# A change to a kernel

A Trainium2 kernel in raw Bass. Each change is traced through the code before it is run; then its result is given, and at the end why.

## The inputs

From the reference program:

~~~python
kernel_name = 'mk_conv_seq_d2_conv_nchw512_5059f5'
~~~

The reference program's inputs, by name, type and shape:

~~~text
x: float32 [8, 512, 128, 128]
L0_conv_w_down: float32 [256, 2, 3, 3]
L0_conv_w_conv: float32 [8, 2]
L0_conv_w_up: float32 [512]
L1_conv_bias: float32 [512]
L1_conv_up_filter: float32 [12]
L1_conv_down_filter: float32 [12]
~~~

## The kernel

This version passes the check below. Parts that the changes do not touch are left out, as marked.

~~~python
from contextlib import ExitStack
import numpy as np
import concourse.bass as bass
from concourse import mybir
ALU = mybir.AluOpType
ACT = mybir.ActivationFunctionType
AX = mybir.AxisListType
F32 = mybir.dt.float32
P = 128
B, CH, H, W = 8, 512, 128, 128
C = CH // 2
CB = C // P
HO, WO = H // 2, W // 2
PX = HO * WO
TAPS = 2 * 3 * 3
K, N = 8, 2
KM_ITERS, EM_ITERS = 10, 10
EPS = 1e-6
FT = 12
UH, UW = 2 * H, 2 * W
SLOPE, GAIN = 0.2, 2.0 ** 0.5
QR = 16
NQ = HO // QR
IN_ROWS = 2 * QR + 1
V_ROWS = 9
T_ROWS = QR - V_ROWS
GR = P // B
G_PX = PX // GR
HALF = P // 2
T = 32
NT = P // T
UP_REACH = [(max(0, 2 * T * r - 5), min(UH, 2 * T * (r + 1) + 5)) for r in range(NT)]
DN_REACH = ((0, 67), (61, 128))
UNITS = B * CH // 2
LOWS = 4
def constants():
# ... lines 37 to 53 left out
    parts["lin"] = np.concatenate([lin, np.zeros((P - HO, H), np.float32)])
    assert (i0[1:-1] == np.repeat(np.arange(HO - 1), 2)).all() and f[0] == f[-1] == 0 and i0[-1] == HO - 1
    parts["lin_rest"] = np.broadcast_to(f[1:-1], (P, 2 * (WO - 1)))
    t = np.arange(FT)[None, :, None]
# ... lines 58 to 67 left out
def build(nc, x, w_down, w_conv, w_up, bias, up_filter, down_filter, consts, out):
    at = constants()[1]
    ctx = ExitStack()
    with ctx:
        def sb(name, shape, dt=F32):
            return ctx.enter_context(nc.sbuf_tensor(name, shape, dt))
        def sem(name):
            return ctx.enter_context(nc.semaphore(name))
        conv_dram = nc.dram_tensor("conv_dram", (B * C, PX), F32, kind="Internal").ap()
        mean_dram = nc.dram_tensor("mean_dram", (B, K, PX), F32, kind="Internal").ap()
        bank = [ctx.enter_context(nc.psum_tensor(f"bank{i}", [P, 512], F32)) for i in range(8)]
# ... lines 79 to 89 left out
        def const(name):
            a, b = at[name]
            return cst[:, a:b]
# ... lines 93 to 97 left out
        def convolution():
            with ExitStack() as own:
                def sb(name, shape, dt=F32):
                    return own.enter_context(nc.sbuf_tensor(name, shape, dt))
                def sem(name):
                    return own.enter_context(nc.semaphore(name))
# ... lines 104 to 115 left out
                UB = CB * NQ
                order = [(i, kh, kw) for i in range(2) for kh in (1, 0, 2) for kw in (1, 0, 2)]
                def conv_in(n, i, kh, kw, r0, r1):
                    c0 = (1, 0, 1)[kw]
                    return rows_in[n % 2][:, i, 2 * r0 + kh:2 * (r1 - 1) + kh + 1:2, c0:c0 + 2 * (63 if kw == 0 else 64) - 1:2]
                block = own.enter_context(nc.Block())
                @block.sync
                def _(sp):
                    sp.dma_start(cst[:], consts[:, 0:n_small]).then_inc(small_loaded, 16)
                    with nc.allow_non_contiguous_dma(reason="a few small weights"):
                        sp.dma_start(tap_w[:], w_down.rearrange("(b c) i h w -> c b (i h w)", b=CB)).then_inc(small_loaded, 16)
                    sp.dma_start(up_f[:], up_filter.rearrange("(o t) -> o t", o=1).to_broadcast([P, FT])).then_inc(small_loaded, 16)
                    sp.dma_start(down_f[:], down_filter.rearrange("(o t) -> o t", o=1).to_broadcast([P, FT])).then_inc(small_loaded, 16)
                    sp.dma_start(w_up_all[:], w_up.rearrange("(o t) -> o t", o=1).to_broadcast([P, CH])).then_inc(small_loaded, 16)
                    sp.dma_start(wc_all[:].rearrange("p k n -> p (k n)"), w_conv.rearrange("k n -> (k n)").rearrange("(o t) -> o t", o=1).to_broadcast([P, K * N])).then_inc(small_loaded, 16)
                    for b in range(B):
                        sp.dma_start(bias_all[:, b * CH:(b + 1) * CH], bias.rearrange("(o t) -> o t", o=1).to_broadcast([P, CH])).then_inc(small_loaded, 16)
                    sp.dma_start(taps[:], consts[:, n_small:n_small + 2 * FT * UH]).then_inc(taps_loaded, 16)
                    def load(b, n, wait):
                        cb, q = n // NQ, n % NQ
                        if wait is not None:
                            sp.wait_ge(v_done, wait)
                            sp.wait_ge(t_done, wait)
                        lo = 1 if q == 0 else 0
                        src = x[bass.ds(b, 1)] if not isinstance(b, int) else x[b:b + 1]
                        src = src.rearrange("o (b c i) h w -> (o b) c i h w", b=CB, i=2)[cb]
                        sp.dma_start(rows_in[n % 2][:, :, lo:, :],
                                     src[:, :, 2 * QR * q - 1 + lo:2 * QR * (q + 1), :]).then_inc(in_loaded[n % 2], 16)
                    for n in range(UB):
                        load(0, n, n - 1 if n >= 2 else None)
                    with sp.Fori(1, B) as b:
                        for n in range(UB):
                            load(b, n, UB * b + n - 1)
                @block.vector
                def _(v):
                    v.memset(ones[:], 1.0).then_inc(ready, 1)
                    v.wait_ge(small_loaded, 16 * (6 + B))
                    v.tensor_tensor(diag[:], ident[:, None, :].to_broadcast([P, CB * TAPS, P]),
                                    tap_w[:].rearrange("p b t -> p (b t)")[:, :, None].to_broadcast([P, CB * TAPS, P]),
                                    ALU.mult).then_inc(diag_ready, 1)
                    v.wait_ge(taps_loaded, 16)
                    v.tensor_scalar(up_f[:], up_f[:], 2.0, None, ALU.mult).then_inc(ready, 1)
                    v.wait_ge(ready, 2)
                    n = 2
                    for t in range(FT):
                        for mat, f, k in ((up_t[:], up_f, 0), (down_t[:].rearrange("p j o -> p (j o)"), down_f, 1)):
                            where = taps[:, (k * FT + t) * UH:(k * FT + t + 1) * UH]
                            if t == 0:
                                v.tensor_scalar(mat, where, f[:, t:t + 1], None, ALU.mult).then_inc(ready, 1)
                            else:
                                v.wait_ge(ready, n - 1)
                                v.scalar_tensor_tensor(out=mat, in0=where, scalar=f[:, t:t + 1], in1=mat,
                                                       op0=ALU.mult, op1=ALU.add).then_inc(ready, 1)
                            n += 1
                    def unit(b, n, first):
                        cb, q = n // NQ, n % NQ
                        v.wait_ge(in_loaded[n % 2], 16 * (n // 2 + 1) if first else (16 * (UB // 2)) * b + 16 * (n // 2 + 1))
                        if not (first and n < 2):
                            v.wait_ge(conv_stored[n % 2], 16 * (n // 2) if first else (16 * (UB // 2)) * b + 16 * (n // 2))
                        for s, (i, kh, kw) in enumerate(order):
                            r0 = 1 if (q == 0 and kh == 0) else 0
                            dst = conv[n % 2][:, r0:V_ROWS, (1 if kw == 0 else 0):]
                            w = tap_w[:, cb, (i * 3 + kh) * 3 + kw:(i * 3 + kh) * 3 + kw + 1]
                            src = conv_in(n, i, kh, kw, r0, V_ROWS)
                            last = s == TAPS - 1
                            if s == 0:
                                ins = v.tensor_scalar(dst, src, w, None, ALU.mult)
                            else:
                                v.wait_ge(vec_step, (TAPS - 1) * n + s if first else (TAPS - 1) * UB * b + ((TAPS - 1) * n + s))
                                ins = v.scalar_tensor_tensor(out=dst, in0=src, scalar=w, in1=dst, op0=ALU.mult, op1=ALU.add)
                            ins.then_inc(v_done if last else vec_step, 1)
                    for n in range(UB):
                        unit(0, n, True)
                    with v.Fori(1, B) as b:
                        for n in range(UB):
                            unit(b, n, False)
                @block.tensor
                def _(pe):
                    pe.wait_ge(diag_ready, 1)
                    def unit(b, n, first):
                        cb = n // NQ
                        pe.wait_ge(in_loaded[n % 2], 16 * (n // 2 + 1) if first else (16 * (UB // 2)) * b + 16 * (n // 2 + 1))
                        if not (first and n < 2):
                            pe.wait_ge(t_copied, n - 1 if first else UB * b + (n - 1))
                        acc = bank[n % 2][:, 0:T_ROWS * WO].rearrange("p (r w) -> p r w", r=T_ROWS)
                        for s, (i, kh, kw) in enumerate(order):
                            mm = pe.matmul(acc[:, :, (1 if kw == 0 else 0):],
                                           diag[:, cb * TAPS + (i * 3 + kh) * 3 + kw, :],
                                           conv_in(n, i, kh, kw, V_ROWS, QR), start=(s == 0), stop=(s == TAPS - 1),
                                           skip_group_check=True)
                        mm.then_inc(t_done, 1)
                    for n in range(UB):
                        unit(0, n, True)
                    with pe.Fori(1, B) as b:
                        for n in range(UB):
                            unit(b, n, False)
                @block.scalar
                def _(act):
                    def unit(b, n, first):
                        cb, q = n // NQ, n % NQ
                        act.wait_ge(t_done, n + 1 if first else UB * b + (n + 1))
                        if not (first and n < 2):
                            act.wait_ge(conv_stored[n % 2], 16 * (n // 2) if first else (16 * (UB // 2)) * b + 16 * (n // 2))
                        nc.scalar.activation(conv[n % 2][:, V_ROWS:, :].rearrange("p r w -> p (r w)"),
                                             bank[n % 2][:, 0:T_ROWS * WO], ACT.Copy).then_inc(t_copied, 1)
                        act.wait_ge(t_copied, n + 1 if first else UB * b + (n + 1))
                        act.wait_ge(v_done, n + 1 if first else UB * b + (n + 1))
                        rows = conv_dram[cb * P:(cb + 1) * P] if first else conv_dram[bass.ds(C * b + cb * P, P)]
                        act.dma_start(rows[:, q * QR * WO:(q + 1) * QR * WO],
                                      conv[n % 2][:].rearrange("p r w -> p (r w)")).then_inc(conv_stored[n % 2], 16)
                    for n in range(UB):
                        unit(0, n, True)
                    with act.Fori(1, B) as b:
                        for n in range(UB):
                            unit(b, n, False)
                    for i in range(2):
                        act.wait_ge(conv_stored[i], 16 * B * UB // 2)
        def clusters(soh, sohn):
            with ExitStack() as own:
                def sb(name, shape, dt=F32):
                    return own.enter_context(nc.sbuf_tensor(name, shape, dt))
                def sem(name):
                    return own.enter_context(nc.semaphore(name))
                NB = PX // P
# ... lines 240 to 270 left out
                step = sem("step")
# ... lines 272 to 290 left out
                ITERS = KM_ITERS + 1
                STEPS = 11
                block = own.enter_context(nc.Block())
                @block.sync
                def _(sp):
                    for cb in range(CB):
                        sp.dma_start(xx[:, cb, :], conv_dram[cb * P:(cb + 1) * P]).then_inc(xx_loaded, 16)
# ... lines 298 to 300 left out
                    def chain(ins):
                        nonlocal n
                        n += 1
                        ins.then_inc(step, 1)
                        v.wait_ge(step, n)
# ... lines 306 to 329 left out
                        def chain_r(ins):
                            nonlocal m
                            m += 1
                            ins.then_inc(step, 1)
                            v.wait_ge(step, r * STEPS + (base + m))
# ... lines 335 to 376 left out
                    chain(v.tensor_tensor(same[:], same[:], const("before").rearrange("p (k j) -> p k j", k=K), ALU.mult))
# ... lines 378 to 435 left out
                def _(act):
                    for t in range(NB * CB // 4):
                        cb, b0 = t % CB, 4 * (t // CB)
                        act.wait_ge(tr_ready, t + 1)
                        nc.scalar.activation(xs_t[:, b0:b0 + 4, cb * P:(cb + 1) * P],
                                             bank[4 + t % 4][:].rearrange("p (t c) -> p t c", t=4), ACT.Copy).then_inc(tr_copied, 1)
                    for t in range(8):
                        act.wait_ge(cl_mm, t + 1)
                        nc.scalar.activation(cl[:, t * 512:(t + 1) * 512], bank[t % 2][0:K, :], ACT.Copy).then_inc(cl_copied, 1)
                    act.wait_ge(cl_mean, 1)
                    nc.scalar.activation(xs[0:K, 0, :], cl[:], ACT.Square, bias=cl_neg[:, 0:1],
                                         accum_out=spread[:, 0:1]).then_inc(cl_spread, 1)
        def cluster_means(sohn):
            with ExitStack() as own:
                def sb(name, shape, dt=F32):
                    return own.enter_context(nc.sbuf_tensor(name, shape, dt))
                def sem(name):
                    return own.enter_context(nc.semaphore(name))
# ... lines 454 to 459 left out
                T = PX // 512
                block = own.enter_context(nc.Block())
                @block.sync
                def _(sp):
                    for b in range(B):
                        if b >= 2:
                            sp.wait_ge(cm_mm, T * (b - 1))
                        sp.dma_start(xb[b % 2][:], conv_dram[b * C:(b + 1) * C].rearrange("(j c) p -> c j p", j=CB)).then_inc(xb_loaded[b % 2], 16)
                @block.tensor
                def _(pe):
                    for b in range(B):
                        pe.wait_ge(xb_loaded[b % 2], 16 * (b // 2 + 1))
                        for t in range(T):
                            u = b * T + t
                            if u >= 4:
                                pe.wait_ge(cm_copied, u - 3)
                            for j in range(CB):
                                mm = pe.matmul(bank[u % 4][0:K, :], sohn[:, j, :], xb[b % 2][:, j, t * 512:(t + 1) * 512],
                                               start=(j == 0), stop=(j == CB - 1))
                            mm.then_inc(cm_mm, 1)
                @block.scalar
                def _(act):
                    for b in range(B):
                        if b >= 2:
                            act.wait_ge(cm_stored[b % 2], 16 * (b // 2))
                        for t in range(T):
                            u = b * T + t
                            act.wait_ge(cm_mm, u + 1)
                            nc.scalar.activation(cm[b % 2][:, t * 512:(t + 1) * 512], bank[u % 4][0:K, :], ACT.Copy).then_inc(cm_copied, 1)
                        act.wait_ge(cm_copied, T * (b + 1))
                        act.dma_start(mean_dram[b], cm[b % 2][:]).then_inc(cm_stored[b % 2], 16)
                    for i in range(2):
                        act.wait_ge(cm_stored[i], 16 * B // 2)
        def mixture(soh):
            with ExitStack() as own:
                def sb(name, shape, dt=F32):
                    return own.enter_context(nc.sbuf_tensor(name, shape, dt))
                def sem(name):
                    return own.enter_context(nc.semaphore(name))
                NK = N * K
# ... lines 500 to 548 left out
                def _(sp):
                    for b in range(B):
                        sp.dma_start(data[b * GR:(b + 1) * GR], mean_dram[b].rearrange("k (g p) -> g k p", g=GR)).then_inc(data_loaded, 16)
                @block.vector
                def _(v):
                    n = 0
                    def chain(ins, wait=True):
                        nonlocal n
                        n += 1
                        ins.then_inc(step, 1)
                        if wait:
                            v.wait_ge(step, n)
# ... lines 561 to 576 left out
                    PER = 1 + (NK - N) + 3 + N + 4 + 8
                    with v.Fori(0, EM_ITERS) as r:
                        m = 0
                        def chain_r(ins, wait=True):
                            nonlocal m
                            m += 1
                            ins.then_inc(step, 1)
                            if wait:
                                v.wait_ge(step, r * PER + (base + m))
# ... lines 586 to 609 left out
                        for i in range(N):
                            for src, o in ((data, 0), (data2, NK)):
                                for k in range(K):
                                    v.tensor_tensor_reduce(out=scrap[:, k + K * (i if o == 0 else 1 - i), :],
                                                           in0=src[:, k, :], in1=resp[:, i, :], scale=1.0, scalar=0.0,
                                                           op0=ALU.mult, op1=ALU.add, accum_out=sums[:, o + i * K + k:o + i * K + k + 1]).then_inc(partial, 1)
                                v.wait_ge(partial, r * (4 * K + 1) + (2 * i + (o > 0) + 1) * K)
# ... lines 617 to 655 left out
                def _(pe):
                    pe.wait_ge(data_loaded, 16 * B)
                    pe.matmul(bank[0][:, 0:K], const("first_of_batch"), data[:, :, 0], start=True, stop=True)
                    pe.matmul(bank[0][:, K:NK], const("last_of_batch"), data[:, :, G_PX - 1], start=True, stop=True)
                    pe.wait_ge(moments, 1)
                    pe.matmul(bank[1][:, 0:K], const("same_batch"), sums[:, 0:K], start=True, stop=True).then_inc(moments_mm, 1)
                    pe.wait_ge(moments, 2)
                    pe.matmul(bank[2][:, 0:K], const("same_batch"), sums[:, K:2 * K], start=True, stop=True).then_inc(moments_mm, 1)
                    with pe.Fori(0, EM_ITERS) as r:
                        pe.wait_ge(partial, r * (4 * K + 1) + (4 * K + 1))
                        pe.matmul(bank[3][:, 0:2 * NK + N], const("same_batch"), sums[:], start=True, stop=True).then_inc(total, 1)
                    pe.wait_ge(y_ready, 1)
                    pe.transpose(bank[4][0:K, 0:P], y[:], ident)
                    for j in range(CB):
                        mm = pe.transpose(bank[5][0:K, j * P:(j + 1) * P], soh[:, j, :], ident)
                    mm.then_inc(yt_mm, 1)
                    pe.wait_ge(yb_ready, 1)
                    for b in range(B):
                        if b >= 2:
                            pe.wait_ge(gate_used, b - 1)
                        pe.matmul(bank[b % 2][:, 0:C], y_b[:, b, :], soh_t[:], start=True, stop=True).then_inc(gate_mm, 1)
                @block.scalar
                def _(act):
                    with act.Fori(0, EM_ITERS) as r:
                        act.wait_ge(params, r + 1)
                        nc.scalar.activation(lvar[:], var[:], ACT.Ln).then_inc(logs, 1)
                        nc.scalar.activation(lwts[:], wts[:], ACT.Ln).then_inc(logs, 1)
                        for k in range(K):
                            for i in range(N):
                                nc.scalar.activation(sq[:, i * K + k, :], data[:, k, :], ACT.Square,
                                                     bias=mu_neg[:, i * K + k:i * K + k + 1]).then_inc(squared, 1)
                        act.wait_ge(shifted, r + 1)
                        nc.scalar.activation(resp[:], maha[:], ACT.Exp).then_inc(expd, 1)
                    act.wait_ge(z_ready, 1)
                    nc.scalar.activation(y[:], z[:], ACT.Exp, scale=-1.0).then_inc(e_ready, 1)
        def resample():
            with ExitStack() as own:
                def sb(name, shape, dt=F32):
                    return own.enter_context(nc.sbuf_tensor(name, shape, dt))
                def sem(name):
                    return own.enter_context(nc.semaphore(name))
                img = [sb(f"img{i}", [P, 2, 2, W]) for i in range(2)]
                low = sb("low", [P, LOWS, WO])
                low_v = sb("low_v", [P, LOWS, WO])
                low_d = sb("low_d", [P, LOWS, WO - 1])
                low_f = sb("low_f", [P, LOWS, WO - 1, 2])
                lift = [sb(f"lift{i}", [P, LOWS, W]) for i in range(2)]
                x_sum = [sb(f"x_sum{i}", [P, 2, 2, W]) for i in range(2)]
                up1 = [sb(f"up1_{i}", [P, 2, 2, UH]) for i in range(2)]
                slope_t = [[sb(f"slope_t{e}_{i}", [P, 2 * UW]) for i in range(2)] for e in range(2)]
                leaky = [sb(f"leaky{i}", [P, 2, 2, 2, UW]) for i in range(2)]
                dn1 = [sb(f"dn1_{i}", [P, 2, 2, 2, H]) for i in range(2)]
                res = [sb(f"res{i}", [P, 4, W]) for i in range(2)]
                img_loaded = [sem(f"img_loaded{i}") for i in range(2)]
                low_loaded = sem("low_loaded")
                res_stored = [sem(f"res_stored{i}") for i in range(2)]
                biased = sem("biased")
                b1_mm = sem("b1_mm")
                b1_out = sem("b1_out")
                lift_step = sem("lift_step")
                lifted = sem("lifted")
                x_summed = sem("x_summed")
                padded = sem("padded")
                up_step = sem("up_step")
                u1_out0 = sem("u1_out0")
                u1_out1 = sem("u1_out1")
                slope_out = sem("slope_out")
                leaky_out = sem("leaky_out")
                d1_mm = sem("d1_mm")
                d1_out = sem("d1_out")
                d2_mm = sem("d2_mm")
                res_ready = sem("res_ready")
                u1_acc = bank[0:2]
                u2_acc = (bank[2:4], bank[4:6])
                d1_acc = bank[6:8]
                d2_acc = bank[1]
                b1_acc = bank[7][:, 0:LOWS * WO]
                images = x.rearrange("b c h w -> h (b c) w")
                results = out.rearrange("b c h w -> h (b c) w")
                lows = conv_dram.rearrange("c (h w) -> h c w", h=HO)
                ITEMS = ((1, 0), (2, 0, 0), (2, 1, 1), (2, 0, 1), (2, 1, 0), (1, 1))
                STEPS = 2 * len(ITEMS)
                PAIRS = UNITS // 2
                FIRST, LAST = -2, PAIRS + 2
                STEP = 4
                PE_STEP = 2
                LOOP0, LOOP1 = STEP, PAIRS - STEP
                def schedule(eng, slot, step=STEP):
                    for u in range(FIRST, LOOP0):
                        slot(u, 0, u)
                    with eng.Fori(LOOP0 // step, LOOP1 // step) as r:
                        for m in range(step):
                            slot(None, r, m)
                    for u in range(LOOP1, LAST + 1):
                        slot(u, 0, u)
                def has(u, lag):
                    return u is None or 0 <= u - lag < PAIRS
                def after(u, n):
                    return u is None or u >= n
                def cnt(u, r, m, k, per=1, of=1, step=STEP):
                    if u is not None:
                        return (u + k) // of * per
                    return r * (step // of * per) + (m + k) // of * per
                block = own.enter_context(nc.Block())
                @block.sync
                def _(sp):
                    def load_low(u, r, m):
                        g = cnt(u, r, m, 4, per=2)
                        done = cnt(u, r, m, 4, of=2)
                        if u is None:
                            g, done = sp.snap(g), sp.snap(done)
                        if after(u, -2):
                            sp.wait_ge(b1_mm, done)
                        sp.dma_start(low[0:HO], lows[:, bass.ds(g, LOWS), :] if u is None else lows[:, g:g + LOWS, :]).then_inc(low_loaded, 16)
                    def load_img(u, r, m):
                        p = m % 2
                        g = cnt(u, r, m, 2, per=4)
                        used = cnt(u, r, m, 1)
                        if u is None:
                            g, used = sp.snap(g), sp.snap(used)
                        if after(u, 0):
                            sp.wait_ge(x_summed, used)
                        sp.dma_start(img[p][:].rearrange("p e i w -> p (e i) w"),
                                     images[:, bass.ds(g, 4), :] if u is None else images[:, g:g + 4, :]).then_inc(img_loaded[p], 16)
                    def store(u, r, m):
                        p = (m - 3) % 2
                        g = (u - 3) * 4 if u is not None else sp.snap(r * (4 * STEP) + (m - 3) * 4)
                        sp.wait_ge(res_ready, cnt(u, r, m, -2))
                        sp.dma_start(results[:, bass.ds(g, 4), :] if u is None else results[:, g:g + 4, :], res[p][:]).then_inc(res_stored[p], 16)
                    def slot(u, r, m):
                        if has(u, -2):
                            load_img(u, r, m)
                        if m % 2 == 0 and has(u, -4):
                            load_low(u, r, m)
                        if has(u, 3):
                            store(u, r, m)
                    slot(-4, 0, -4)
                    schedule(sp, slot)
                    for i in range(2):
                        sp.wait_ge(res_stored[i], 16 * PAIRS // 2)
                @block.gpsimd
                def _(pool):
                    pool.wait_ge(small_loaded, 16)
                    weights = const("lin_rest").rearrange("p (w t) -> p w t", t=2)[:, None].to_broadcast([P, LOWS, WO - 1, 2])
                    def add_bias(u, r, m):
                        p = (m + 1) % 2
                        pool.wait_ge(img_loaded[p], cnt(u, r, m, 1 + 2, per=16, of=2))
                        g = cnt(u, r, m, 1, per=4)
                        bg = bias_all[:, bass.ds(g, 4)] if u is None else bias_all[:, g:g + 4]
                        pix = img[p][:].rearrange("p e i w -> p (e i) w")
                        nc.gpsimd.tensor_tensor(pix, pix, bg[:, :, None].to_broadcast([P, 4, W]), ALU.add).then_inc(biased, 1)
                    def widen(u, r, m):
                        dst = lift[(m // 2 + 1) % 2]
                        if after(u, 2):
                            pool.wait_ge(x_summed, cnt(u, r, m, 0))
                        pool.wait_ge(b1_out, cnt(u, r, m, 4, of=2))
                        nc.gpsimd.tensor_tensor(low_d[:], low_v[:, :, 1:WO], low_v[:, :, 0:WO - 1], ALU.subtract).then_inc(lift_step, 1)
                        nc.gpsimd.tensor_copy(dst[:, :, 0:W:W - 1], low_v[:, :, 0:WO:WO - 1]).then_inc(lift_step, 1)
                        pool.wait_ge(lift_step, cnt(u, r, m, 2, per=3, of=2) + 1)
                        nc.gpsimd.tensor_tensor(low_f[:], low_d[:, :, :, None].to_broadcast([P, LOWS, WO - 1, 2]), weights,
                                                ALU.mult).then_inc(lift_step, 1)
                        pool.wait_ge(lift_step, cnt(u, r, m, 2, per=3, of=2) + 3)
                        nc.gpsimd.tensor_tensor(dst[:, :, 1:W - 1].rearrange("p c (w t) -> p c w t", t=2), low_f[:],
                                                low_v[:, :, 0:WO - 1, None].to_broadcast([P, LOWS, WO - 1, 2]), ALU.add).then_inc(lifted, 1)
                    def slot(u, r, m):
                        if has(u, -1):
                            add_bias(u, r, m)
                        if m % 2 == 0 and has(u, -2):
                            widen(u, r, m)
                    schedule(pool, slot)
                @block.tensor
                def _(pe):
                    pe.wait_ge(ready, 2 + 2 * FT)
                    pe.wait_ge(padded, 1)
                    def down(acc, src, j, first):
                        a, b = DN_REACH[j]
                        return pe.matmul(acc[:, a:b], src, down_t[:, j, a:b], start=first, stop=False, skip_group_check=True)
                    def cols(c):
                        return slice(HALF * c, HALF * (c + 1))
                    def rise(acc, src, rt, first):
                        a, b = UP_REACH[rt]
                        for c in range(2):
                            mm = pe.matmul(acc[cols(c), a:b], src[:, cols(c)], up_t[T * rt:T * (rt + 1), a:b],
                                           start=first, stop=False, skip_group_check=True)
                        return mm
                    def first_down(e, p):
                        for j in range(2):
                            for i in range(2):
                                for k in range(2):
                                    for c in range(2):
                                        mm = down(d1_acc[e][cols(c), (2 * j + i) * H:(2 * j + i + 1) * H],
                                                  leaky[p][:, e, i, k, cols(2 * j + c)], k, j == i == k == 0)
                        mm.then_inc(d1_mm, 1)
                    def slot(u, r, m):
                        group = m % 2 == 0 and has(u, -2)
                        p = m % 2
                        used = set()
                        for t in range(STEPS if has(u, 0) or has(u, 1) else 0):
                            if t >= 2:
                                pe.wait_ge(up_step, cnt(u, r, m, 0, per=STEPS, step=PE_STEP) + (t - 1))
                            for rt in range(NT):
                                at = (t - 3 * rt) % STEPS
                                item, half = ITEMS[at // 2], at % 2
                                rows = slice(T * rt, T * (rt + 1))
                                if item[0] == 1 and has(u, 0):
                                    i = item[1]
                                    if not used & {(1, 0), (1, 1)}:
                                        pe.wait_ge(x_summed, cnt(u, r, m, 1, step=PE_STEP))
                                    if item not in used and i == 0 and after(u, 1):
                                        pe.wait_ge(u1_out0, cnt(u, r, m, 0, step=PE_STEP))
                                    if item not in used and i == 1 and after(u, 1):
                                        pe.wait_ge(u1_out1, cnt(u, r, m, 0, step=PE_STEP))
                                        if after(u, 4):
                                            pe.wait_ge(res_ready, cnt(u, r, m, -3, step=PE_STEP))
                                    mm = rise(u1_acc[i][:, half * UH:(half + 1) * UH], x_sum[p][rows, half, i, :], rt, item not in used)
                                    used.add(item)
                                if item[0] == 2 and has(u, 1):
                                    e, i = item[1:]
                                    if item not in used:
                                        if i == 0:
                                            pe.wait_ge(u1_out0, cnt(u, r, m, 0, step=PE_STEP))
                                        else:
                                            pe.wait_ge(u1_out1, cnt(u, r, m, 0, step=PE_STEP))
                                        if after(u, 2):
                                            pe.wait_ge(leaky_out, cnt(u, r, m, -2, per=4, step=PE_STEP) + (2 * e + i + 1))
                                    mm = rise(u2_acc[e][i][:, half * UW:(half + 1) * UW], up1[1 - p][rows, i, e, half * P:(half + 1) * P],
                                              rt, item not in used)
                                    used.add(item)
                            mm.then_inc(up_step, 1)
                        if group:
                            pe.wait_ge(low_loaded, cnt(u, r, m, 2 + 2, per=16, of=2, step=PE_STEP))
                            if after(u, 3):
                                pe.wait_ge(d1_out, cnt(u, r, m, -2, per=2, step=PE_STEP))
                            for c in range(2):
                                mm = pe.matmul(b1_acc[cols(c)], const("lin")[:, cols(c)], low[:].rearrange("p c w -> p (c w)"),
                                               start=True, stop=True)
                            mm.then_inc(b1_mm, 1)
                        if has(u, 2):
                            pe.wait_ge(leaky_out, cnt(u, r, m, -1, per=4, step=PE_STEP))
                            if after(u, 3):
                                pe.wait_ge(d1_out, cnt(u, r, m, -3, per=2, step=PE_STEP) + 1)
                            first_down(0, p)
                        if has(u, 3):
                            pe.wait_ge(d1_out, cnt(u, r, m, -2, per=2, step=PE_STEP))
                            if has(u, 0):
                                pe.wait_ge(u1_out1, cnt(u, r, m, 1, step=PE_STEP))
                            elif after(u, 4):
                                pe.wait_ge(res_ready, cnt(u, r, m, -3, step=PE_STEP))
                            for e in range(2):
                                for i in range(2):
                                    for j in range(2):
                                        for c in range(2):
                                            mm = down(d2_acc[cols(c), (2 * e + i) * W:(2 * e + i + 1) * W],
                                                      dn1[1 - p][:, e, j, i, cols(c)], j, e == i == j == 0)
                            mm.then_inc(d2_mm, 1)
                        if has(u, 2):
                            if after(u, 3):
                                pe.wait_ge(d1_out, cnt(u, r, m, -2, per=2, step=PE_STEP))
                            if group:
                                pe.wait_ge(b1_out, cnt(u, r, m, 4, of=2, step=PE_STEP))
                            first_down(1, p)
                    schedule(pe, slot, PE_STEP)
                @block.scalar
                def _(act):
                    def slope(u, r, m, e):
                        for i in range(2):
                            if after(u, 2):
                                act.wait_ge(leaky_out, cnt(u, r, m, -2, per=4) + (2 * e + i + 1))
                            nc.scalar.activation(slope_t[e][i][:], u2_acc[e][i][:], ACT.Copy, scale=SLOPE * GAIN).then_inc(slope_out, 1)
                    def slot(u, r, m):
                        p = m % 2
                        if has(u, 1):
                            act.wait_ge(up_step, cnt(u, r, m, 1, per=STEPS))
                            slope(u, r, m, 0)
                        if m % 2 == 0 and has(u, -2):
                            act.wait_ge(b1_mm, cnt(u, r, m, 4, of=2))
                            if after(u, 0):
                                act.wait_ge(lifted, cnt(u, r, m, 2, of=2))
                            nc.scalar.activation(low_v[:].rearrange("p c w -> p (c w)"), b1_acc, ACT.Copy).then_inc(b1_out, 1)
                        if has(u, 1):
                            slope(u, r, m, 1)
                        if has(u, 0):
                            act.wait_ge(up_step, cnt(u, r, m, 1, per=STEPS))
                            nc.scalar.activation(up1[p][:, 0].rearrange("p e h -> p (e h)"), u1_acc[0][:], ACT.Copy).then_inc(u1_out0, 1)
                        if has(u, 3):
                            act.wait_ge(d2_mm, cnt(u, r, m, -2))
                            if after(u, 5):
                                act.wait_ge(res_stored[1 - p], cnt(u, r, m, -3, per=16, of=2))
                            nc.scalar.activation(res[1 - p][:].rearrange("p i w -> p (i w)"), d2_acc[:], ACT.Copy).then_inc(res_ready, 1)
                        if has(u, 2):
                            for e in range(2):
                                act.wait_ge(d1_mm, cnt(u, r, m, -2, per=2) + (e + 1))
                                if e == 0 and after(u, 4):
                                    act.wait_ge(d2_mm, cnt(u, r, m, -3))
                                nc.scalar.activation(dn1[p][:, e].rearrange("p j i h -> p (j i h)"), d1_acc[e][:], ACT.Copy).then_inc(d1_out, 1)
                    schedule(act, slot)
                @block.vector
                def _(v):
                    v.memset(low[HO:P], 0.0).then_inc(padded, 1)
                    def slot(u, r, m):
                        if has(u, 0):
                            v.wait_ge(up_step, cnt(u, r, m, 1, per=STEPS))
                            v.tensor_copy(up1[m % 2][:, 1].rearrange("p e h -> p (e h)"), u1_acc[1][:]).then_inc(u1_out1, 1)
                        if has(u, 1):
                            if after(u, 3):
                                v.wait_ge(d1_mm, cnt(u, r, m, -2, per=2))
                            for e in range(2):
                                for i in range(2):
                                    v.wait_ge(slope_out, cnt(u, r, m, -1, per=4) + (2 * e + i + 1))
                                    v.scalar_tensor_tensor(out=leaky[1 - m % 2][:, e, i].rearrange("p k w -> p (k w)"), in0=u2_acc[e][i][:],
                                                           scalar=GAIN, in1=slope_t[e][i][:], op0=ALU.mult, op1=ALU.max).then_inc(leaky_out, 1)
                        if has(u, -1):
                            n = (m + 1) % STEP
                            v.wait_ge(lifted, cnt(u, r, m, 1 + 2, of=2))
                            v.wait_ge(biased, cnt(u, r, m, 2))
                            for e in range(2):
                                for i in range(2):
                                    c0 = cnt(u, r, m, 1, per=4) + (2 * e + i)
                                    cf = coef[:, bass.ds(c0, 1)] if u is None else coef[:, c0:c0 + 1]
                                    ins = v.scalar_tensor_tensor(out=x_sum[n % 2][:, e, i, :], in0=lift[n // 2][:, 2 * (n % 2) + e, :],
                                                                 scalar=cf, in1=img[n % 2][:, e, i, :], op0=ALU.mult, op1=ALU.add)
                            ins.then_inc(x_summed, 1)
                    schedule(v, slot)
        soh = sb("soh", [P, CB, K])
        sohn = sb("sohn", [P, CB, K])
        convolution()
        clusters(soh, sohn)
        cluster_means(sohn)
        mixture(soh)
        resample()
_NAMES = ["x", "L0_conv_w_down", "L0_conv_w_conv", "L0_conv_w_up", "L1_conv_bias", "L1_conv_up_filter", "L1_conv_down_filter"]
def kernel(**inputs):
    import concourse.bacc as _bacc
    from concourse.bass_utils import run_bass_kernel_spmd as _run
    nc = _bacc.Bacc("TRN2", target_bir_lowering=False, num_devices=1)
    arrays, args = {}, []
    for name in _NAMES:
        a = np.ascontiguousarray(inputs[name])
        arrays[f"in_{name}"] = a
        args.append(nc.dram_tensor(f"in_{name}", a.shape, mybir.dt.from_np(a.dtype), kind="ExternalInput").ap())
    a = constants()[0]
    arrays["in_consts"] = a
    args.append(nc.dram_tensor("in_consts", a.shape, F32, kind="ExternalInput").ap())
    out = nc.dram_tensor("out_0", (B, CH, H, W), F32, kind="ExternalOutput").ap()
    build(nc, *args, out)
    r = _run(nc, [arrays], core_ids=[0])
    return r.results[0]["out_0"]
~~~

## The check

Each version is built for the chip and then run in the instruction-level simulator with its race detector on. The run must end, and the outputs must be finite and agree with the reference within bounds. A version can fail by a data race, a semaphore race, a deadlock, NaN or inf, wrong values, a read of memory that it has not written, or a refusal by the build. The simulator fills memory that was never written with NaN and refuses most reads of bytes that still belong to an earlier tile. The race detector takes semaphore waits and drains, with what follows from them, as order. Queue order serves between TensorE's matmuls and transposes, except in the row-tile case below; on another engine it does not order a compute instruction's write after an earlier compute instruction's read, whatever the distance. It also counts as data races, when nothing orders them, two engines on one PSUM bank and 32-partition quadrant, reads included; two matmuls from different row tiles of one tiling mode into one bank and quadrant; and two Pool instructions in which different Q7 cores both read or both write the same 16 partitions, the cores being counted from each operand's start partition. A wait on an engine's compute instruction covers its earlier compute instructions. Most reads of SBUF or PSUM bytes last written under another tensor's name are refused, padding included.

## Change 1, to the kernel above

~~~diff
--- before.py
+++ after.py
@@ -736,10 +736,10 @@
                 ITEMS = ((1, 0), (2, 0, 0), (2, 1, 1), (2, 0, 1), (2, 1, 0), (1, 1))
                 STEPS = 2 * len(ITEMS)
                 PAIRS = UNITS // 2
-                FIRST, LAST = -2, PAIRS + 2
+                FIRST, LAST = -4, PAIRS + 2
                 STEP = 4
                 PE_STEP = 2
-                LOOP0, LOOP1 = STEP, PAIRS - STEP
+                LOOP0, LOOP1 = STEP, PAIRS - 2 * STEP
                 def schedule(eng, slot, step=STEP):
                     for u in range(FIRST, LOOP0):
                         slot(u, 0, u)
@@ -760,20 +760,20 @@
                 @block.sync
                 def _(sp):
                     def load_low(u, r, m):
-                        g = cnt(u, r, m, 4, per=2)
-                        done = cnt(u, r, m, 4, of=2)
+                        g = cnt(u, r, m, 6, per=2)
+                        done = cnt(u, r, m, 6, of=2)
                         if u is None:
                             g, done = sp.snap(g), sp.snap(done)
-                        if after(u, -2):
+                        if after(u, -4):
                             sp.wait_ge(b1_mm, done)
                         sp.dma_start(low[0:HO], lows[:, bass.ds(g, LOWS), :] if u is None else lows[:, g:g + LOWS, :]).then_inc(low_loaded, 16)
                     def load_img(u, r, m):
-                        p = m % 2
-                        g = cnt(u, r, m, 2, per=4)
-                        used = cnt(u, r, m, 1)
+                        p = (m + 1) % 2
+                        g = cnt(u, r, m, 3, per=4)
+                        used = cnt(u, r, m, 2)
                         if u is None:
                             g, used = sp.snap(g), sp.snap(used)
-                        if after(u, 0):
+                        if after(u, -1):
                             sp.wait_ge(x_summed, used)
                         sp.dma_start(img[p][:].rearrange("p e i w -> p (e i) w"),
                                      images[:, bass.ds(g, 4), :] if u is None else images[:, g:g + 4, :]).then_inc(img_loaded[p], 16)
@@ -783,13 +783,14 @@
                         sp.wait_ge(res_ready, cnt(u, r, m, -2))
                         sp.dma_start(results[:, bass.ds(g, 4), :] if u is None else results[:, g:g + 4, :], res[p][:]).then_inc(res_stored[p], 16)
                     def slot(u, r, m):
-                        if has(u, -2):
+                        if has(u, -3):
                             load_img(u, r, m)
-                        if m % 2 == 0 and has(u, -4):
+                        if m % 2 == 0 and has(u, -6):
                             load_low(u, r, m)
                         if has(u, 3):
                             store(u, r, m)
-                    slot(-4, 0, -4)
+                    for u in range(-6, FIRST):
+                        slot(u, 0, u)
                     schedule(sp, slot)
                     for i in range(2):
                         sp.wait_ge(res_stored[i], 16 * PAIRS // 2)
@@ -798,29 +799,29 @@
                     pool.wait_ge(small_loaded, 16)
                     weights = const("lin_rest").rearrange("p (w t) -> p w t", t=2)[:, None].to_broadcast([P, LOWS, WO - 1, 2])
                     def add_bias(u, r, m):
-                        p = (m + 1) % 2
-                        pool.wait_ge(img_loaded[p], cnt(u, r, m, 1 + 2, per=16, of=2))
-                        g = cnt(u, r, m, 1, per=4)
+                        p = m % 2
+                        pool.wait_ge(img_loaded[p], cnt(u, r, m, 2 + 2, per=16, of=2))
+                        g = cnt(u, r, m, 2, per=4)
                         bg = bias_all[:, bass.ds(g, 4)] if u is None else bias_all[:, g:g + 4]
                         pix = img[p][:].rearrange("p e i w -> p (e i) w")
                         nc.gpsimd.tensor_tensor(pix, pix, bg[:, :, None].to_broadcast([P, 4, W]), ALU.add).then_inc(biased, 1)
                     def widen(u, r, m):
-                        dst = lift[(m // 2 + 1) % 2]
-                        if after(u, 2):
-                            pool.wait_ge(x_summed, cnt(u, r, m, 0))
-                        pool.wait_ge(b1_out, cnt(u, r, m, 4, of=2))
+                        dst = lift[(m // 2) % 2]
+                        if after(u, 0):
+                            pool.wait_ge(x_summed, cnt(u, r, m, 2))
+                        pool.wait_ge(b1_out, cnt(u, r, m, 6, of=2))
                         nc.gpsimd.tensor_tensor(low_d[:], low_v[:, :, 1:WO], low_v[:, :, 0:WO - 1], ALU.subtract).then_inc(lift_step, 1)
                         nc.gpsimd.tensor_copy(dst[:, :, 0:W:W - 1], low_v[:, :, 0:WO:WO - 1]).then_inc(lift_step, 1)
-                        pool.wait_ge(lift_step, cnt(u, r, m, 2, per=3, of=2) + 1)
+                        pool.wait_ge(lift_step, cnt(u, r, m, 4, per=3, of=2) + 1)
                         nc.gpsimd.tensor_tensor(low_f[:], low_d[:, :, :, None].to_broadcast([P, LOWS, WO - 1, 2]), weights,
                                                 ALU.mult).then_inc(lift_step, 1)
-                        pool.wait_ge(lift_step, cnt(u, r, m, 2, per=3, of=2) + 3)
+                        pool.wait_ge(lift_step, cnt(u, r, m, 4, per=3, of=2) + 3)
                         nc.gpsimd.tensor_tensor(dst[:, :, 1:W - 1].rearrange("p c (w t) -> p c w t", t=2), low_f[:],
                                                 low_v[:, :, 0:WO - 1, None].to_broadcast([P, LOWS, WO - 1, 2]), ALU.add).then_inc(lifted, 1)
                     def slot(u, r, m):
-                        if has(u, -1):
+                        if has(u, -2):
                             add_bias(u, r, m)
-                        if m % 2 == 0 and has(u, -2):
+                        if m % 2 == 0 and has(u, -4):
                             widen(u, r, m)
                     schedule(pool, slot)
                 @block.tensor
@@ -847,7 +848,7 @@
                                                   leaky[p][:, e, i, k, cols(2 * j + c)], k, j == i == k == 0)
                         mm.then_inc(d1_mm, 1)
                     def slot(u, r, m):
-                        group = m % 2 == 0 and has(u, -2)
+                        group = m % 2 == 0 and has(u, -4)
                         p = m % 2
                         used = set()
                         for t in range(STEPS if has(u, 0) or has(u, 1) else 0):
@@ -883,7 +884,7 @@
                                     used.add(item)
                             mm.then_inc(up_step, 1)
                         if group:
-                            pe.wait_ge(low_loaded, cnt(u, r, m, 2 + 2, per=16, of=2, step=PE_STEP))
+                            pe.wait_ge(low_loaded, cnt(u, r, m, 4 + 2, per=16, of=2, step=PE_STEP))
                             if after(u, 3):
                                 pe.wait_ge(d1_out, cnt(u, r, m, -2, per=2, step=PE_STEP))
                             for c in range(2):
@@ -912,31 +913,32 @@
                             if after(u, 3):
                                 pe.wait_ge(d1_out, cnt(u, r, m, -2, per=2, step=PE_STEP))
                             if group:
-                                pe.wait_ge(b1_out, cnt(u, r, m, 4, of=2, step=PE_STEP))
+                                pe.wait_ge(b1_out, cnt(u, r, m, 6, of=2, step=PE_STEP))
                             first_down(1, p)
                     schedule(pe, slot, PE_STEP)
                 @block.scalar
                 def _(act):
-                    def slope(u, r, m, e):
-                        for i in range(2):
-                            if after(u, 2):
-                                act.wait_ge(leaky_out, cnt(u, r, m, -2, per=4) + (2 * e + i + 1))
-                            nc.scalar.activation(slope_t[e][i][:], u2_acc[e][i][:], ACT.Copy, scale=SLOPE * GAIN).then_inc(slope_out, 1)
+                    def slope(u, r, m, e, i):
+                        if after(u, 2):
+                            act.wait_ge(leaky_out, cnt(u, r, m, -2, per=4) + (2 * e + i + 1))
+                        nc.scalar.activation(slope_t[e][i][:], u2_acc[e][i][:], ACT.Copy, scale=SLOPE * GAIN).then_inc(slope_out, 1)
                     def slot(u, r, m):
                         p = m % 2
                         if has(u, 1):
                             act.wait_ge(up_step, cnt(u, r, m, 1, per=STEPS))
-                            slope(u, r, m, 0)
-                        if m % 2 == 0 and has(u, -2):
-                            act.wait_ge(b1_mm, cnt(u, r, m, 4, of=2))
-                            if after(u, 0):
-                                act.wait_ge(lifted, cnt(u, r, m, 2, of=2))
-                            nc.scalar.activation(low_v[:].rearrange("p c w -> p (c w)"), b1_acc, ACT.Copy).then_inc(b1_out, 1)
-                        if has(u, 1):
-                            slope(u, r, m, 1)
+                            slope(u, r, m, 0, 0)
+                            slope(u, r, m, 0, 1)
+                            slope(u, r, m, 1, 0)
                         if has(u, 0):
                             act.wait_ge(up_step, cnt(u, r, m, 1, per=STEPS))
                             nc.scalar.activation(up1[p][:, 0].rearrange("p e h -> p (e h)"), u1_acc[0][:], ACT.Copy).then_inc(u1_out0, 1)
+                        if has(u, 1):
+                            slope(u, r, m, 1, 1)
+                        if m % 2 == 0 and has(u, -4):
+                            act.wait_ge(b1_mm, cnt(u, r, m, 6, of=2))
+                            if after(u, -2):
+                                act.wait_ge(lifted, cnt(u, r, m, 4, of=2))
+                            nc.scalar.activation(low_v[:].rearrange("p c w -> p (c w)"), b1_acc, ACT.Copy).then_inc(b1_out, 1)
                         if has(u, 3):
                             act.wait_ge(d2_mm, cnt(u, r, m, -2))
                             if after(u, 5):
@@ -964,13 +966,13 @@
                                     v.wait_ge(slope_out, cnt(u, r, m, -1, per=4) + (2 * e + i + 1))
                                     v.scalar_tensor_tensor(out=leaky[1 - m % 2][:, e, i].rearrange("p k w -> p (k w)"), in0=u2_acc[e][i][:],
                                                            scalar=GAIN, in1=slope_t[e][i][:], op0=ALU.mult, op1=ALU.max).then_inc(leaky_out, 1)
-                        if has(u, -1):
-                            n = (m + 1) % STEP
-                            v.wait_ge(lifted, cnt(u, r, m, 1 + 2, of=2))
-                            v.wait_ge(biased, cnt(u, r, m, 2))
+                        if has(u, -2):
+                            n = (m + 2) % STEP
+                            v.wait_ge(lifted, cnt(u, r, m, 2 + 2, of=2))
+                            v.wait_ge(biased, cnt(u, r, m, 3))
                             for e in range(2):
                                 for i in range(2):
-                                    c0 = cnt(u, r, m, 1, per=4) + (2 * e + i)
+                                    c0 = cnt(u, r, m, 2, per=4) + (2 * e + i)
                                     cf = coef[:, bass.ds(c0, 1)] if u is None else coef[:, c0:c0 + 1]
                                     ins = v.scalar_tensor_tensor(out=x_sum[n % 2][:, e, i, :], in0=lift[n // 2][:, 2 * (n % 2) + e, :],
                                                                  scalar=cf, in1=img[n % 2][:, e, i, :], op0=ALU.mult, op1=ALU.add)
~~~

### Trace

1. The hunks in order.
- `FIRST` goes from -2 to -4, and `LOOP1` from `PAIRS - STEP` to `PAIRS - 2 * STEP`.
- `load_low` leads by 6 slots and `load_img` by 3 (buffers `low`, `img`; semaphores `b1_mm`, `x_summed`, `low_loaded`, `img_loaded`).
- The sync prologue becomes slots -6 and -5.
- `add_bias` leads by 2 and `widen` by 4 (`img`, `low_v`, `low_d`, `low_f`, `lift`, `lift_step`, `lifted`, `biased`).
- The PE `group` matmul leads by 4 (`b1_acc`, which is bank 7, shared with `d1_acc[1]`), and its two waits use new constants.
- ACT splits `slope` into single halves and moves the `low_v` copy behind the `up1` copy and the last slope.
- DVE writes `x_sum` 2 slots ahead.

2. Schedule bounds. `PAIRS` is 8*512/2/2 = 1024, so `LOOP1` is 1016. The loop covers u = 4 to 1015, r from 1 to 253 with step 4, or 2 to 507 on PE. The largest lead in the loop is `load_low` at u = 1014, for pair 1020: `g` = 2040, four rows, ending at 2044 of 2048. In the tail, u = 1016 gives `has(u, -6)` with 1022 < 1024 and `g` = 2044, ending exactly at 2048. No access leaves its tensor.

3. `img`. At slot u pair u+3 is loaded into `img[(u+1)%2]`, last used by pair u+1. The wait is `x_summed` >= u+2, which means pair u+1 has been summed. At u = -1 it waits for 1, so pair 0 is done. At u = -2 pair 1 goes to a fresh buffer. `add_bias` at slot u reads pair u+2 from `img[u%2]` after 16*((u+4)//2): u = -2 gives 16, u = 0 gives 32 on buffer 0. The counts match the loads.

4. `lift`. `widen` at u = -4, -2, 0 writes groups 0, 1, 2 into `lift[0]`, `lift[1]`, `lift[0]`. Group 2 first waits `x_summed` >= 2, so both pairs of group 0 have been read. DVE's `lift[n // 2]` with `n = (m + 2) % STEP` selects 0 for pairs 0 and 1, and 1 for pairs 2 and 3. DVE waits `lifted` >= (u+4)//2: 1, 1, 2, 2 for u = -2 to 1, which is right. The `lift_step` bases, 3*((u+4)//2), are 0, 3, 6 for those groups and match three increments per group.

5. `x_sum` is now rewritten in the slot that reads it: does DVE overtake PE? At slot u pair u+2 goes into `x_sum[u%2]`, which PE reads for pair u in the same slot. DVE's slot starts with `v.wait_ge(up_step, cnt(u, r, m, 1, per=STEPS))`, so 12*(u+1) steps are complete, all reads of pair u included. For u = -2 and -1 the buffers are fresh. That wait settles it.

6. `low`, one buffer. SP loads group 0 at u = -6 without a wait. At u = -4 it loads group 1 after `b1_mm` >= 1, and at u = -2 group 2 after `b1_mm` >= 2. PE waits `low_loaded` >= 16*((u+6)//2): 16 at u = -4, 32 at -2, 48 at 0. Each increment can only follow the matmul that consumed the earlier load, so there is no mixed count.

7. `b1_acc` in bank 7: is group 0 copied out before group 1's matmul writes there? The writers are `pe.matmul(b1_acc[cols(c)], ...)` at PE slots -4, -2, 0 and so on. The reader is ACT's `nc.scalar.activation(low_v[:]..., b1_acc, ACT.Copy).then_inc(b1_out, 1)`.
The only PE wait on `b1_out` is `pe.wait_ge(b1_out, cnt(u, r, m, 6, of=2, step=PE_STEP))`, inside `if has(u, 2)`, so it starts at u = 2.
At PE slot -2 neither `has(u, 0)` nor `has(u, 1)` holds, so the twelve-step loop does not run and there is no `x_summed` wait. `after(u, 3)` is false, so there is no `d1_out` wait. What remains is `low_loaded` >= 32.

8. What `low_loaded` >= 32 implies. SP at slots -6 and -5 issues only group 0's load. At slot -4, `has(-4, -3)` is false, so no image load runs; `load_low` waits `b1_mm` >= 1, issues group 1 and increments `low_loaded`. `b1_mm` is raised by PE itself. The chain is therefore PE matmul 0, SP, DMA, PE matmul 1, with neither ACT nor `b1_out` in it.
ACT's copy of group 0 also starts on `b1_mm` >= 1, beside the DMA. ACT's read of bank 7, partitions 0 to 127, columns 0 to 255, and PE's write of the same bytes by group 1 are unordered.

9. Does another wait supply the order? PE's waits ahead of its slots are `ready` and `padded`, neither of which follows ACT's copy in this stage. Slot -3 emits no PE instruction, being odd and too early. Before the change group 1's matmul was at slot 0, behind `pe.wait_ge(x_summed, ...)` with value 1; that value required `lifted` >= 1, and Pool's `widen` required `b1_out` >= 1. Moving the matmul to slot -2 leaves that chain behind.
PE slot 0 is similar: its group 2 follows `x_summed` >= 1, which reaches only `b1_out` >= 1, while `low_loaded` >= 48 rests on `b1_mm` >= 2. Group 1's copy is not covered there.

10. Severity. The Trainium skill's PSUM page says that engines must be semaphore-guarded by bank and quadrant and that hardware does not arbitrate. The DMA takes roughly 2 µs in the skill's account, so the ACT copy probably finishes first and the data may be right. The detector, however, counts only waits and drains, with what follows from them, as order between two engines, so the write after the read is a race regardless of spacing.

11. Steady state, for other failures. From u = 2 on, `first_down(1, p)` waits `b1_out` >= (u+6)/2 before bank 7 is reused, and the later group follows `d1_out`. ACT's copy at slot u needs PE's `b1_mm` from the middle of slot u and `lifted` >= (u+4)/2 from Pool's slot u-2, so no cycle forms. PE's `first_down(0, p)` and the d2 matmuls do not wait on the moved copy. The `slope_out` order stays (0,0), (0,1), (1,0), (1,1), which matches DVE's counts. `up1` for pair u is written to `up1[u%2]` while PE's slot u reads the other half. PE has also finished the previous use, since `up_step` >= 12*(u+1) comes first.

12. Weighing. The index shifts are consistent and no deadlock appears. The early slots lose the ordering between ACT's read of bank 7 and PE's next write to it. This is met at PE slot -2, on every schedule, and before any output is stored. The forecast is a data race on `b1_acc`, a PSUM conflict between TensorE and ScalarE.

Verdict before the run: it fails with a data race (chance of passing: 5 in 100).

### Result

The version failed with a data race.

~~~text
PsumBankConflict: PSUM bank conflict (core 0): PE WRITE(bank7) and the earlier Activation READ(bank7) both use PSUM bank 7, partitions 0-31, and nothing orders them: the earlier instruction is Activation instruction #417 and engine PE is only synchronized with Activation instructions through #416.
Prior Instruction I-5660 : ACT Activation wait:S[b1_mm]>=1 out=[dt.float32@low_v_set:[[256, 128], [1, 256]]] in=[dt.float32@bank7_set:[[512, 128], [1, 256]], 0, 1, 0] func=ActivationFunctionType.Copy  update:S[b1_out]++1
Current Instruction I-3150 :  PE Matmult wait:S[low_loaded]>=32 out=[dt.float32@bank7_set:[[512, 64], [1, 256]]] in=[dt.float32@low_set:[[256, 128], [1, 256]], dt.float32@cst_set+600:[[854, 128], [1, 64]]] start_tensor_calc=True stop_tensor_calc=True tile_size=(128, 64) tile_position=(0, 0) 
~~~

## Trying a fix

Steps 7 to 9 found this. Activation #417 is group 0's `b1_out` copy, and the PE matmul behind `low_loaded` >= 32 is group 1's at slot -2. A repair must order every group matmul after the previous copy: `b1_out` >= (u+4)//2, which also covers slots 0 and 2.

~~~diff
--- before.py
+++ after.py
@@ -886,4 +886,6 @@
                         if group:
                             pe.wait_ge(low_loaded, cnt(u, r, m, 4 + 2, per=16, of=2, step=PE_STEP))
+                            if after(u, -2):
+                                pe.wait_ge(b1_out, cnt(u, r, m, 4, of=2, step=PE_STEP))
                             if after(u, 3):
                                 pe.wait_ge(d1_out, cnt(u, r, m, -2, per=2, step=PE_STEP))
~~~

Slots -2, 0 and 2 now wait for `b1_out` 1, 2 and 3, the copies ACT makes two slots earlier. Those copies need only earlier `b1_mm` and `lifted` counts, so no cycle forms. From slot 4 on, `first_down(1, p)` two slots before has already waited for the same count, so the new wait is redundant there. What remains is a second fault hidden behind this early stop, in the shifted counts or the loop's tail; a recount found none. Chance of passing: 90 in 100.

The patched version passed the check.

The run confirms that the added `b1_out` wait orders these reuses of bank 7; the patched version was not run on a chip. It cures the fault and gives up only the overlap of a copy with the next group's matmul. It is redundant at slot 2 too, after `u1_out0` >= 2. The forecast's "need only" is false: ACT's slot 0 copy also follows `up_step` >= 12. By the counts, waiting in `load_low` for `b1_out` at the value it now asks of `b1_mm` would also serve; this was not run.

## Why change 1 failed

The rule, from the check: accesses of two engines to one PSUM bank and 32-partition quadrant must be ordered by waits or drains and what follows from them, and two instructions released by the same count are not ordered by it.

In the first kernel group 1's matmul came at u = 0, behind `x_summed` >= 1, hence `lifted` >= 1, hence `b1_out` >= 1.

On a chip, the Trainium skill says such an overlap raises `PSUM_COLLISION` and spoils data. Whether the DMA's latency hides the copy is not run.

The trace in hindsight. Steps 7 to 9 decided it, and they hold.

Step 9's second gap, at u = 0, recounts correctly: `x_summed` >= 1 reaches only `b1_out` >= 1, while group 2 needs group 1's copy, `b1_out` >= 2. The failing run stopped before it; the patched version closes it with a wait for 2.

The pass of the patched version also supports the shifted counts of steps 3 to 6 and 11 in the simulator. Step 10's timing on a chip remains not run.

To carry over. When a pipeline stage is moved into earlier prologue slots, recheck each reuse of its buffers in those slots: waits that ordered the reader's copy through later stages may be skipped there by their `has` and `after` guards.
